# A change to a kernel

A Trainium2 kernel in raw Bass. Each change is traced through the code before it is run; then its result is given, and at the end why.

## The inputs

From the reference program:

~~~python
kernel_name = 'mk_hybrid_d1_jaxref_r8_e1bbb4'
~~~

The reference program's inputs, by name, type and shape:

~~~text
L0_attn_a_x: float32 [4, 512, 128]
L0_attn_a_Wq: float32 [128, 128]
L0_attn_a_bq: float32 [128]
L0_attn_a_Wk: float32 [128, 128]
L0_attn_a_bk: float32 [128]
L0_attn_a_Wv: float32 [128, 128]
L0_attn_a_bv: float32 [128]
L0_attn_a_Wo: float32 [128, 128]
L0_attn_a_bo: float32 [128]
L0_attn_b_Wqkv_w: float32 [3072, 128]
L0_attn_b_Wqkv_b: float32 [3072]
L0_attn_b_Wo_w: float32 [128, 1024]
L0_attn_b_Wo_b: float32 [128]
L0_attn_b_ghost: float32 [16]
L0_ffn_W_r: float32 [128, 128]
L0_ffn_W_k: float32 [128, 128]
L0_ffn_W_v: float32 [128, 128]
L0_ffn_mu_r: float32 [128]
L0_ffn_mu_k: float32 [128]
~~~

## The kernel

This version passes the check below. Parts that the changes do not touch are left out, as marked.

~~~python
from contextlib import ExitStack
import concourse.bass as bass
from concourse import mybir
F32 = mybir.dt.float32
F32R = mybir.dt.float32r
BF16 = mybir.dt.bfloat16
ALU = mybir.AluOpType
ACT = mybir.ActivationFunctionType
AX_X = mybir.AxisListType.X
P = 128
B = 4
S = 512
TILES = S // P
EPS = 1e-5
FLOAT_MAX = 3.0e38
HEADS = 16
HD_A = P // HEADS
GROUP = 4
GROUPS = HEADS // GROUP
BLK = GROUP * HD_A
SCALE_A = HD_A ** -0.5
STEPS = B * GROUPS
SEGS = 8
# ... lines 24 to 27 left out
HD_B = 64
PAIRS = HEADS // 2
SCALE_B = HD_B ** -0.5
CAUSAL = TILES * (TILES + 1) // 2 * P
ROW_AT = [P * i * (i + 1) // 2 for i in range(TILES + 1)]
SQ = 32
QUADS = P // SQ
SLOTS = 13
RUN = 2 * SLOTS * SQ
BLOCKS_IN = 16 * QUADS * QUADS
def nth(b, per, n):
    return max(b * per + n, 0)
LN_ORDER = [(0, b) for b in range(B)] + [(1, 0), (1, 1), (2, 0), (1, 2), (2, 1), (1, 3), (2, 2), (3, 0), (2, 3), (3, 1)] \
    + [(3, 2), (3, 3)]
LN_AT = {key: n for n, key in enumerate(LN_ORDER)}
class Chip:
# ... lines 44 to 47 left out
    def sems(self, *names):
        return [self.ctx.enter_context(self.nc.semaphore(n)) for n in names]
def memory(c):
    c.ps = c.ctx.enter_context(c.nc.psum_tensor("ps", [P, 8, 512], F32))
    c.x_res = c.sb("x_res", [P, B * TILES, P])
    c.ident = c.sb("ident", [P, P])
# ... lines 54 to 58 left out
    c.zero = c.sb("zero", [P, 1])
    c.minus_one = c.sb("minus_one", [P, 1])
    c.ln_carry = c.sb("ln_carry", [P, 1])
# ... lines 62 to 78 left out
    c.ghost = c.sb("ghost", [P, HEADS])
# ... lines 80 to 83 left out
    c.stats = c.sb("stats", [P, TILES, 6])
    c.mean_var = c.sb("mean_var", [P, TILES, 2])
# ... lines 86 to 99 left out
    c.a_tok = c.sb("a_tok", [P, TILES, P])
    c.a_chan = c.sb("a_chan", [P, S])
    c.xt = c.sb("xt", [P, S + 1])
    c.v_b = c.sb("v_b", [P, TILES, HEADS * HD_B])
    c.neg_max_b = c.sb("neg_max_b", [P, HEADS, TILES])
    c.sum_b = c.sb("sum_b", [P, HEADS, TILES])
    c.den_b = c.sb("den_b", [P, 2, TILES])
    c.inv_b = c.sb("inv_b", [P, 4, 2, TILES])
def semaphores(c):
    c.x0_loaded, c.ident_loaded, c.bias_loaded, c.bva_loaded = c.sems(
        "x0_loaded", "ident_loaded", "bias_loaded", "bva_loaded")
    c.ka_loaded, c.qa_loaded, c.va_loaded, c.x_loaded, c.boa_loaded, c.woa_loaded = c.sems(
        "ka_loaded", "qa_loaded", "va_loaded", "x_loaded", "boa_loaded", "woa_loaded")
    c.wb_loaded, c.later_loaded, c.out_stored = c.sems("wb_loaded", "later_loaded", "out_stored")
    c.ident_high, = c.sems("ident_high")
    c.w_hi, c.w_lo, c.set_const, c.wb_scaled, c.wb_high, c.wb_low = c.sems(
        "w_hi", "w_lo", "set_const", "wb_scaled", "wb_high", "wb_low")
    c.ln_stats, c.ln_mean, c.ln_eps, c.ln_rstd, c.ln_xn, c.ln_turned = c.sems(
        "ln_stats", "ln_mean", "ln_eps", "ln_rstd", "ln_xn", "ln_turned")
    c.xn_hi_ok, c.xn_lo_ok, c.x_bias = c.sems(
        "xn_hi_ok", "xn_lo_ok", "x_bias")
    c.n_ps, c.n_free, c.t_ps, c.t_free, c.oa_ps, c.oa_sb, c.oa_inv = c.sems(
        "n_ps", "n_free", "t_ps", "t_free", "oa_ps", "oa_sb", "oa_inv")
    c.ka_low, c.ka_ok, c.qa_low, c.qa_ok, c.m_hi, c.m_lo = c.sems(
        "ka_low", "ka_ok", "qa_low", "qa_ok", "m_hi", "m_lo")
    c.vb_ps, c.vb_ok, c.qb_ps, c.qb_hi, c.qb_lo, c.kb_ps = c.sems(
        "vb_ps", "vb_ok", "qb_ps", "qb_hi", "qb_lo", "kb_ps")
    c.kb_hi, c.kb_lo, c.s_ps, c.s_max, c.s_exp = c.sems(
        "kb_hi", "kb_lo", "s_ps", "s_max", "s_exp")
# ... lines 129 to 134 stand in the diff
    c.xt_ok, c.dx_ok, c.xr_ok, c.xk_ok, c.r_ps, c.k_ps = c.sems(
        "xt_ok", "dx_ok", "xr_ok", "xk_ok", "r_ps", "k_ps")
    c.r_tanh, c.k_relu, c.kact_ok, c.v_ps, c.gated_ok, c.f_added = c.sems(
        "r_tanh", "k_relu", "kact_ok", "v_ps", "gated_ok", "f_added")
def raw_weights(c):
# ... lines 140 to 143 left out
def first_loads_sync(c, sp, d):
    raw_ka, raw_qa, raw_va = raw_weights(c)
    sp.dma_start(c.x_res[:, 0:TILES, :], d["x"][0].rearrange("(t p) d -> p t d", p=P)).then_inc(c.x0_loaded, 16)
    sp.dma_start(raw_ka, d["wka"]).then_inc(c.ka_loaded, 16)
    sp.dma_start(raw_qa, d["wqa"]).then_inc(c.qa_loaded, 16)
    sp.dma_start(raw_va, d["wva"]).then_inc(c.va_loaded, 16)
    sp.dma_start(c.bva[:], d["bva"].partition_broadcast(P)).then_inc(c.bva_loaded, 16)
    sp.dma_start(c.boa[:], d["boa"].partition_broadcast(P)).then_inc(c.boa_loaded, 16)
    sp.dma_start(c.woa[:], d["woa"]).then_inc(c.woa_loaded, 16)
    for b in range(1, B):
        sp.dma_start(c.x_res[:, b * TILES:(b + 1) * TILES, :],
                     d["x"][b].rearrange("(t p) d -> p t d", p=P)).then_inc(c.x_loaded, 16)
def first_loads_scalar(c, act, d):
    act.dma_start(c.ident[:], d["ident"]).then_inc(c.ident_loaded, 16)
    for dst, src in ((c.bka[:], d["bka"]), (c.low_mask[:], d["low_mask"]), (c.bqa[:], d["bqa"])):
        act.dma_start(dst, src).then_inc(c.bias_loaded, 16)
def set_constants(c, pool):
    pool.memset(c.minus_half[:], -0.5).then_inc(c.set_const, 1)
    pool.memset(c.eps[:], EPS).then_inc(c.set_const, 1)
    pool.memset(c.zero[:], 0.0).then_inc(c.set_const, 1)
# ... lines 164 to 173 left out
def later_loads(c, sp, d):
    n = 0
    for dst, src in ((c.v_b[:].rearrange("p t n -> p (t n)")[:, 0:3 * HEADS * HD_B], d["wb"]),
                     (c.causal_mask[:, S - P:S], d["causal"]), (c.bqkb[:], d["bqkb"])):
        sp.dma_start(dst, src).then_inc(c.wb_loaded, 16)
    for dst, src in ((c.wr[:], d["wr"]), (c.wk[:], d["wk"]), (c.wv[:], d["wv"]), (c.mu[:], d["mu"]),
# ... lines 180 to 182 left out
        sp.dma_start(dst, src).then_inc(c.later_loaded, 16)
        n += 16
    sp.wait_ge(c.later_loaded, n)
def scale_later_weights(c, pool):
# ... lines 187 to 190 left out
    pool.tensor_scalar(raw[:, 0:n_q], raw[:, 0:n_q], SCALE_B, None, ALU.mult).then_inc(c.wb_scaled, 1)
    pool.tensor_scalar(c.bqkb[:, 0, :], c.bqkb[:, 0, :], SCALE_B, None, ALU.mult).then_inc(c.wb_scaled, 1)
    pool.memset(c.causal_mask[:, 0:S - P], 0.0).then_inc(c.wb_scaled, 1)
# ... lines 194 to 202 left out
def ln_statistics(c, dve, l, b):
    k = LN_AT[(l, b)]
    for t in range(TILES):
        dve.bn_stats(c.stats[:, t, :], c.x_res[:, bass.ds(b * TILES + t, 1), :]
                     .rearrange("p a d -> p (a d)")).then_inc(c.ln_stats, 1)
    dve.wait_ge(c.ln_eps, k)
    dve.wait_ge(c.ln_stats, nth(k, TILES, TILES))
    if k > 0:
        dve.wait_ge(c.ln_xn, TILES * k)
    dve.memset(c.ln_carry[:], 0.0)
    for t in range(TILES):
        dve.bn_aggr(c.mean_var[:, t, :], c.stats[:, t, :]).then_inc(c.ln_mean, 1)
def ln_normalise(c, dve, l, b):
# ... lines 216 to 218 left out
    for t in range(TILES):
        dve.tensor_scalar(c.xn[:, t, :], c.x_res[:, bass.ds(b * TILES + t, 1), :]
                          .rearrange("p a d -> p (a d)"), c.mean_var[:, t, 0:1], c.rstd[:, t:t + 1],
                          ALU.subtract, ALU.mult).then_inc(c.ln_xn, 1)
def ln_pool(c, pool, l, b):
    k = LN_AT[(l, b)]
    pool.wait_ge(c.ln_mean, nth(k, TILES, TILES))
    pool.tensor_tensor(c.var_eps[:], c.mean_var[:, :, 1], c.eps[:], ALU.add).then_inc(c.ln_eps, 1)
    pool.wait_ge(c.ln_eps, k + 1)
    pool.wait_ge(c.ln_xn, nth(k, TILES, 0))
    pool.tensor_tensor(c.rstd[:], c.var_eps[:], c.minus_half[:], ALU.pow).then_inc(c.ln_rstd, 1)
def ln_tensor(c, pe, l, b, bank):
    k = LN_AT[(l, b)]
    for t in range(TILES):
        pe.wait_ge(c.ln_xn, nth(k, TILES, t + 1))
        mm = pe.transpose(c.ps[:, bank, t * P:(t + 1) * P], c.xn[:, t, :], c.ident[:])
    mm.then_inc(c.ln_turned, 1)
# ... lines 236 to 240 left out
def add_bias(c, pool, l, b, bias):
    pool.wait_ge(c.ln_xn, TILES * (LN_AT[(l, b)] + 1))
    x_b = c.x_res[:, bass.ds(b * TILES, TILES), :]
    pool.tensor_tensor(x_b, x_b, bias[:].rearrange("p (a d) -> p a d", a=1).broadcast_to([P, TILES, P]),
                       ALU.add).then_inc(c.x_bias, 1)
class Mixing:
    def __init__(self, c, f, b):
        self.c, self.b, self.l, self.k = c, b, 2 * f + 1, f * B + b
        self.f, self.ln = f, LN_AT[(2 * f + 1, b)]
        if self.k < 2:
            flat, first = c.probs[:].rearrange("p s n -> p (s n)"), 10 * CAUSAL
        else:
            flat, first = c.v_a[:].rearrange("p b t h d -> p (b t h d)"), 0
        self.dx, self.xr, self.xk, self.gated, self.relu_k, self.k_act, self.tanh_r = \
            [flat[:, first + n * S:first + (n + 1) * S] for n in range(7)]
    def turn_input(self, pe, bank):
        pe.wait_ge(self.c.r_tanh, self.k)
        ln_tensor(self.c, pe, self.l, self.b, bank)
    def keys(self, pe, bank):
        c, k = self.c, self.k
        pe.wait_ge(c.gated_ok, k)
        pe.wait_ge(c.xk_ok, k + 1)
        pe.matmul(c.ps[:, bank, :], c.wk[:], self.xk, start=True, stop=True).then_inc(c.k_ps, 1)
    def receptance(self, pe, bank, shared=False):
        c, k = self.c, self.k
        pe.wait_ge(c.xt_ok, k + 1)
        pe.wait_ge(c.xr_ok, k + 1)
        if shared:
            pe.wait_ge(c.kact_ok, k + 1)
        for t in range(TILES):
            tok = slice(t * P, (t + 1) * P)
            mm = pe.matmul(c.ps[:, bank, tok], self.xr[:, tok], c.wr[:], start=True, stop=True)
        mm.then_inc(c.r_ps, 1)
    def values(self, pe, bank, shared=False):
        c, k = self.c, self.k
        pe.wait_ge(c.kact_ok, k + 1)
        if shared:
            pe.wait_ge(c.r_tanh, k + 1)
        for t in range(TILES):
            tok = slice(t * P, (t + 1) * P)
            mm = pe.matmul(c.ps[:, bank, tok], self.k_act[:, tok], c.wv[:], start=True, stop=True)
        mm.then_inc(c.v_ps, 1)
    def statistics(self, dve):
        if self.f == 0:
            dve.wait_ge(self.c.n_free, n_done("W", self.b))
        else:
            dve.wait_ge(self.c.b_added, self.b + 1)
        ln_statistics(self.c, dve, self.l, self.b)
    def normalise(self, engine):
        ln_normalise(self.c, engine, self.l, self.b)
    def reciprocal(self, pool):
        ln_pool(self.c, pool, self.l, self.b)
# ... lines 293 to 306 left out
    def rectified(self, dve, bank):
# ... lines 308 to 310 left out
        dve.tensor_scalar(self.relu_k, c.ps[:, bank, :], 0.0, None, ALU.max).then_inc(c.k_relu, 1)
    def squared(self, engine):
# ... lines 313 to 315 left out
        engine.tensor_tensor(self.k_act, self.relu_k, self.relu_k, ALU.mult).then_inc(c.kact_ok, 1)
    def rectify(self, act, bank):
        c, k = self.c, self.k
        act.wait_ge(c.k_ps, k + 1)
        act.wait_ge(c.kact_ok, k)
        act.activation(self.relu_k, c.ps[:, bank, :], ACT.Relu).then_inc(c.k_relu, 1)
# ... lines 322 to 326 left out
    def gate(self, dve, bank):
        c, k = self.c, self.k
        dve.wait_ge(c.r_tanh, k + 1)
        dve.wait_ge(c.v_ps, k + 1)
        dve.wait_ge(c.f_added, k)
        dve.scalar_tensor_tensor(out=self.gated, in0=self.tanh_r, scalar=1.0, in1=c.ps[:, bank, :],
                                 op0=ALU.add, op1=ALU.mult).then_inc(c.gated_ok, 1)
    def add(self, dve):
        c, k = self.c, self.k
        dve.wait_ge(c.gated_ok, k + 1)
        x_b = c.x_res[:, self.b * TILES:(self.b + 1) * TILES, :]
        dve.scalar_tensor_tensor(out=x_b, in0=self.gated.rearrange("p (t d) -> p t d", t=TILES),
                                 scalar=0.5, in1=x_b, op0=ALU.mult, op1=ALU.add).then_inc(c.f_added, 1)
    def keep_input(self, act, bank):
        c, k = self.c, self.k
        act.wait_ge(c.ln_turned, self.ln + 1)
        act.wait_ge(c.xr_ok, k)
        act.activation(c.xt[:, 1:S + 1], c.ps[:, bank, :], ACT.Copy).then_inc(c.xt_ok, 1)
    def receive(self, act, bank):
        c, k = self.c, self.k
        act.wait_ge(c.r_ps, k + 1)
        act.wait_ge(c.gated_ok, k)
        act.activation(self.tanh_r, c.ps[:, bank, :], ACT.Tanh, scale=0.5).then_inc(c.r_tanh, 1)
    def store(self, sp, out):
        sp.wait_ge(self.c.f_added, self.k + 1)
        sp.dma_start(out[self.b].rearrange("(t p) d -> p t d", p=P),
                     self.c.x_res[:, self.b * TILES:(self.b + 1) * TILES, :]).then_inc(self.c.out_stored, 16)
# ... lines 354 to 392 left out
def attention(c, d, out):
    nc, ps = c.nc, c.ps
    LAST = STEPS - 1
    ALL = B * PAIRS
    UNITS_OF_PAIR = 2 * TILES
    flat = c.probs[:].rearrange("p s n -> p (s n)")
    mix = [Mixing(c, f, b) for f in range(2) for b in range(B)]
# ... lines 400 to 415 left out
    def turned_of(s, i):
# ... lines 417 to 419 left out
        at = n % SEGS
# ... lines 421 to 423 left out
    def p_rows(i):
        return flat[:, 0:2 * CAUSAL].rearrange("p (a n) -> p a n", a=2)[:, :, ROW_AT[i]:ROW_AT[i + 1]]
    def squares(n):
        at = 2 * CAUSAL + (n % 2) * QUADS * RUN
        return flat[:, at:at + QUADS * RUN].rearrange("p (g r) -> p g r", g=QUADS)
    def turned(n):
        if n % 3 == 2:
            wide = c.q_stack[:].rearrange("p s n -> p (s n)").bitcast(F32)
            return wide[:, 0:QUADS * RUN].rearrange("p (g r) -> p g r", g=QUADS)
        at = 2 * CAUSAL + (2 + n % 3) * QUADS * RUN
        return flat[:, at:at + QUADS * RUN].rearrange("p (g r) -> p g r", g=QUADS)
    def blocks_in(n):
        return c.odd_in if n % 2 else c.even_in
    def out_at(n):
        return c.a_chan[:] if n % 2 else c.o_sb[:]
    inv_chan = c.pre[:, 1, :]
    def exchange(engine, n, g, parts=range(4)):
        engine.wait_ge(c.squares_ok, UNITS_OF_PAIR * (n + 1))
        wait(engine, c.ob_ps, n - 2)
        for h in parts:
            engine.dma_start(turned(n)[SQ * h:SQ * (h + 1), g, :], squares(n)[SQ * g:SQ * (g + 1), h, :])\
                  .then_inc(blocks_in(n), 16)
    VALUE_STEPS = (0, 1, 2, 4)
    OUT_STEP = 3
    def values_before(n):
        b, p = divmod(n, PAIRS)
        return 2 * TILES * b + 2 * sum(1 for v in VALUE_STEPS if v < p)
# ... lines 451 to 458 stand in the diff
        return v % TILES, v % (2 * TILES) // TILES
    def wait(engine, sem, count):
        if count > 0:
            engine.wait_ge(sem, count)
    with nc.Block() as block:
        @block.tensor
        def _(pe):
            def n_slot(*key):
                if key in N_LAST:
                    pe.wait_ge(c.n_free, N_AT[key])
                elif N_AT[key] >= 3:
                    pe.wait_ge(c.n_free, N_AT[key] - 2)
                return ps[:, n_bank(key), :]
            def t_slot(*key):
                if T_AT[key] >= 4:
# ... lines 474 to 476 left out
                    elif before[0] == "F":
                        pe.wait_ge(c.xt_ok, 1)
# ... lines 479 to 490 left out
            def project_values(b):
                out = n_slot("V", b)
                for t in range(TILES):
                    tok = slice(t * P, (t + 1) * P)
                    mm = three_passes(pe, out[:, tok], (c.xn_hi[:, tok], c.xn_lo[:, tok]), (c.wva_hi[:], c.wva_lo[:]))
                mm.then_inc(c.n_ps, 1)
            def turn_input(b):
                t_slot("LN", b)
                ln_tensor(c, pe, 0, b, t_bank(("LN", b)))
            def segment(s, i):
                turned = turned_of(s, i)
                for a in range(2):
# ... lines 503 to 510 left out
                    if turned is not None:
                        n, g, j, kt = turned
# ... lines 513 to 517 left out
            def turn_maxima(g):
# ... lines 519 to 521 left out
                for qt in range(TILES):
                    mm = pe.matmul(out[:, qt * P:(qt + 1) * P],
                                   c.max_cols[:, qt, :, :].rearrange("p j r -> p (j r)"), c.ident_r[:],
                                   start=False, stop=qt == TILES - 1)
                mm.then_inc(c.t_ps, 1)
            def times_values(g, kt):
# ... lines 528 to 532 left out
                pe.wait_ge(c.t_free, t_done("T", SEGS * g + 2 * kt + 1, 1))
                for j in range(GROUP):
                    mm = pe.matmul(ps[BLK * j:BLK * (j + 1), 7, :],
                                   c.v_a[:, b % 2, kt, GROUP * (g % GROUPS) + j, :], probs(j, kt),
                                   start=(kt == 0), stop=(kt == TILES - 1))
                mm.then_inc(c.oa_ps, 1)
            def turn_output(g):
                pe.wait_ge(c.oa_sb, g + 1)
                out = n_slot("O", g)
                for qt in range(TILES):
                    mm = pe.transpose(out[:, qt * P:(qt + 1) * P], c.o_sb[:, qt * P:(qt + 1) * P], c.ident[:])
                mm.then_inc(c.n_ps, 1)
            def turn_batch(b):
                pe.wait_ge(c.n_free, n_done("O", GROUPS * b + GROUPS - 1))
                out = ps[:, t_bank(("A", b)), :] if b == B - 1 else t_slot("A", b)
                for t in range(TILES):
                    mm = pe.transpose(out[:, t * P:(t + 1) * P], c.a_tok[:, t, :], c.ident[:])
                mm.then_inc(c.t_ps, 1)
            def output_product(b):
                pe.wait_ge(c.t_free, t_done("A", b))
                out = n_slot("W", b)
                for t in range(TILES):
                    mm = pe.matmul(out[:, t * P:(t + 1) * P], c.a_chan[:, t * P:(t + 1) * P], c.woa[:],
                                   start=True, stop=True)
                mm.then_inc(c.n_ps, 1)
# ... lines 558 to 594 left out
            def project_b(n, which, bank, done):
                col = which * HEADS * HD_B + (n % PAIRS) * P
                three_passes(pe, ps[:, bank, :], (c.wb_hi[:, col:col + P], c.wb_lo[:, col:col + P]),
                             (c.xn_hi[:], c.xn_lo[:])).then_inc(done, 1)
            def scores(n, i):
                w = (i + 1) * P
                q = slice(i * P, (i + 1) * P)
# ... lines 602 to 604 left out
                wait(pe, c.s_exp, UNITS_OF_PAIR * n + 2 * i - 2)
                for q_part, k_part in ((0, 2), (1, 2), (0, 3)):
                    for a in range(2):
                        rows = slice(HD_B * a, HD_B * (a + 1))
                        mm = pe.matmul(ps[:, 2 * (i % 2) + a, 0:w], part(n, q_part)[rows, q],
                                       part(n, k_part)[rows, 0:w],
                                       start=(q_part, k_part) == (0, 2), stop=(q_part, k_part) == (0, 3))
                mm.then_inc(c.s_ps, 1)
# ... lines 613 to 634 stand in the diff
                        h = (2 * n + a) % HEADS
                        first = (a * SLOTS + 4 * kt) * SQ
                        rows = slice(HD_B * a, HD_B * (a + 1))
                        out = ps[rows, 6, :].rearrange("p (g n) -> p g n", g=QUADS)[:, :, kt * SQ:P]
                        mm = pe.matmul(out, c.v_b[:, kt, h * HD_B:(h + 1) * HD_B],
                                       turned(n)[:, :, first:first + P - kt * SQ],
                                       start=(kt == 0), stop=(kt == TILES - 1))
                if kts[-1] == TILES - 1:
                    mm.then_inc(c.ob_ps, 1)
            def project_values_b(n, v):
                t, half = value_tile(v)
                tok = slice(t * P, (t + 1) * P)
                col = 2 * HEADS * HD_B + half * S
# ... lines 648 to 651 left out
                three_passes(pe, ps[:, value_bank(v), :], (c.xn_hi[:, tok], c.xn_lo[:, tok]),
                             (c.wb_hi[:, col:col + S], c.wb_lo[:, col:col + S])).then_inc(c.vb_ps, 1)
            def output_product_b(n):
                b, p = divmod(n, PAIRS)
                pe.wait_ge(c.o_normal, n + 1)
                if p == 0:
                    wait(pe, c.b_added, b)
                    pe.matmul(ps[:, 4, :], c.causal_mask[0:SQ, 0:P], c.causal_mask[0:SQ, :], start=True, stop=False)
                for t in range(TILES):
                    tok = slice(t * P, (t + 1) * P)
                    mm = pe.matmul(ps[:, 4, tok], out_at(n)[:, tok], c.wob[:, p, :],
                                   start=False, stop=(p == PAIRS - 1 and t == TILES - 1))
                mm.then_inc(c.wob_ps, 1)
            def all_values(n):
                times_values_b(n, range(TILES))
            def project_next(n):
                b, p = divmod(n, PAIRS)
                wait(pe, c.vb_ok, values_before(n))
                if p == PAIRS - 1:
                    pe.wait_ge(c.xn_lo_ok, B + b + 2)
                project_b(n + 1, 0, 7, c.qb_ps)
                m = mix[2 + (n - 1) // PAIRS]
                if p == 4:
                    pe.wait_ge(c.xt_ok, m.k + 1)
# ... lines 676 to 679 left out
                if p == 0 and n > 0:
                    pe.wait_ge(c.gated_ok, m.k + 1)
                project_b(n + 1, 1, 5, c.kb_ps)
            def last_steps():
# ... lines 684 to 725 left out
                pe.wait_ge(c.gated_ok, 2)
                pe.wait_ge(c.r_tanh, 2)
            def step_b(n):
# ... lines 729 to 746 left out
                else:
                    wait(pe, c.kb_lo, min(n + 2, ALL))
# ... lines 749 to 762 left out
                if n >= 4:
                    output_product_b(n - 4)
                if n >= 3:
                    turn_reciprocals(n - 3)
# ... lines 767 to 769 left out
            turn_input(0)
# ... lines 771 to 777 left out
            pe.wait_ge(c.woa_loaded, 16)
            pe.wait_ge(c.set_const, 8)
            pe.wait_ge(c.ident_high, 1)
            for s in range(STEPS):
                step(s)
# ... lines 783 to 806 stand in the diff
                j, qt = scores_of(s, i)
                if i == 0 and s >= 2:
                    dve.wait_ge(c.m_lo, s - 1)
                for a in range(2):
                    dve.wait_ge(c.n_ps, n_done("N", s, i, a))
                    dve.tensor_reduce(c.neg_max[:, s % 2, j + a, qt:qt + 1], ps[:, n_bank(("N", s, i, a)), :], AX_X,
                                      ALU.max, negate=True).then_inc(c.n_free, 1)
            def divide(g):
                at = BLK * (g % GROUPS)
                o = ps[:, n_bank(("O", g)), :].rearrange("p (t j d) -> p t j d", t=TILES, j=GROUP)
                dve.wait_ge(c.n_ps, n_done("O", g))
                dve.reciprocal(c.inv_a[:], o[:, :, :, HD_A]).then_inc(c.oa_inv, 1)
# ... lines 819 to 821 left out
                dve.tensor_tensor(c.a_tok[:, :, at:at + BLK].rearrange("p t (j d) -> p t j d", j=GROUP),
                                  o[:, :, :, 0:HD_A],
                                  c.inv_a[:].rearrange("p t (j a) -> p t j a", a=1)
                                  .broadcast_to([P, TILES, GROUP, HD_A]), ALU.mult).then_inc(c.n_free, 1)
            def keep_values(b):
# ... lines 827 to 829 left out
                dve.tensor_tensor(c.v_a[:, b % 2, :, :, 0:HD_A],
                                  ps[:, n_bank(("V", b)), :].rearrange("p (t h d) -> p t h d", t=TILES, h=HEADS),
                                  c.bva[:].rearrange("p (a h d) -> p a h d", a=1, h=HEADS)
                                  .broadcast_to([P, TILES, HEADS, HD_A]), ALU.add).then_inc(c.n_free, 1)
            def add_output(b):
                dve.wait_ge(c.n_ps, n_done("W", b))
                dve.wait_ge(c.x_bias, b + 1)
# ... lines 837 to 843 left out
            def stack_first_q():
                dve.wait_ge(c.t_free, t_done("Q", 0))
                dve.tensor_scalar(q_low(0), c.pre[:, 1, :], c.low_mask[:, 1:2], None, ALU.mult).then_inc(c.qa_low, 1)
# ... lines 847 to 867 left out
            def low(n, which, hi_ready, done, bank=7):
                dve.wait_ge(hi_ready, n + 1)
                dve.scalar_tensor_tensor(out=part(n, 2 * which + 1), in0=ps[:, bank, :],
                                         scalar=c.bqkb[:, which, n % PAIRS:n % PAIRS + 1],
                                         in1=part(n, 2 * which).bitcast(F32),
                                         op0=ALU.add, op1=ALU.subtract).then_inc(done, 1)
            def maxima_b(n, i):
                w = (i + 1) * P
                dve.wait_ge(c.s_ps, TILES * n + i + 1)
                if i == 0:
                    wait(dve, c.s_exp, UNITS_OF_PAIR * (n - PAIRS + 1))
                for a in range(2):
                    h = (2 * n + a) % HEADS
                    s = ps[:, 2 * (i % 2) + a, 0:w]
                    dve.tensor_tensor_reduce(out=s, in0=s, in1=c.causal_mask[:, S - w:S], scale=-1.0,
                                             scalar=FLOAT_MAX, op0=ALU.add, op1=ALU.min,
                                             accum_out=c.neg_max_b[:, h, i:i + 1]).then_inc(c.s_max, 1)
            def turn_squares(n, i):
                dve.wait_ge(c.s_exp, UNITS_OF_PAIR * n + 2 * i + 2)
                if i == 0:
                    wait(dve, blocks_in(n), BLOCKS_IN * (n // 2))
                for a in range(2):
# ... lines 890 to 904 stand in the diff
                dve.wait_ge(c.vb_ps, v + 1)
                wait(dve, c.ob_ps, PAIRS * b if half else PAIRS * b - PAIRS // 2)
                dve.tensor_tensor(c.v_b[:, kt, half * S:(half + 1) * S], ps[:, value_bank(v), :],
                                  c.bvb[:, half * S:(half + 1) * S], ALU.add).then_inc(c.vb_ok, 1)
            def add_output_b(b):
                dve.wait_ge(c.wob_ps, PAIRS * (b + 1))
                dve.wait_ge(c.x_bias, B + b + 1)
                x_b = c.x_res[:, b * TILES:(b + 1) * TILES, :]
                dve.tensor_tensor(x_b, ps[:, 4, :].rearrange("p (t d) -> p t d", t=TILES), x_b, ALU.add)\
                   .then_inc(c.b_added, 1)
            def input_low_b(b, bank=7):
                dve.wait_ge(c.xn_hi_ok, B + b + 1)
                dve.tensor_tensor(c.xn_lo[:], ps[:, bank, :], c.xn_hi[:].bitcast(F32), ALU.subtract)\
                   .then_inc(c.xn_lo_ok, 1)
            def last_steps():
# ... lines 920 to 936 left out
                mix[1].gate(dve, 1)
                mix[1].add(dve)
                low(0, 1, c.kb_hi, c.kb_lo, 2)
                mix[2].statistics(dve)
            def step_b(n):
                b, p = divmod(n, PAIRS)
                m = mix[2 + b]
                maxima_b(n, 0)
                if n == 0:
                    divide(LAST)
                if n >= 1:
                    turn_squares(n - 1, 3)
                maxima_b(n, 1)
# ... lines 950 to 960 stand in the diff
                if p == 7:
                    m.gate(dve, 5)
# ... lines 963 to 969 stand in the diff
                    if b + 1 < B:
                        dve.wait_ge(c.f_added, b + 2)
                        ln_statistics(c, dve, 2, b + 1)
                if p == 4:
# ... lines 974 to 980 stand in the diff
            dve.tensor_copy(c.ident_r[:], c.ident[:]).then_inc(c.ident_high, 1)
            dve.wait_ge(c.x0_loaded, 16)
            ln_statistics(c, dve, 0, 0)
            dve.wait_ge(c.ka_loaded, 16)
            split_weights(c, dve, c.wka_hi[:], c.wka_lo[:], raw_ka, 1)
# ... lines 986 to 993 left out
            dve.wait_ge(c.x_loaded, (B - 1) * 16)
            dve.wait_ge(c.bva_loaded, 16)
            dve.wait_ge(c.set_const, 8)
            for s in range(STEPS):
                step(s)
# ... lines 999 to 1015 stand in the diff
            def keep_k(n):
                act.wait_ge(c.t_ps, t_done("K", n))
                act.wait_ge(c.ka_ok, n)
                act.activation(c.pre[:, 0, :], ps[:, t_bank(("K", n)), :], ACT.Identity,
                               bias=c.bka[:, n % GROUPS:n % GROUPS + 1]).then_inc(c.t_free, 1)
# ... lines 1021 to 1025 left out
            def set_maxima(g):
                act.wait_ge(c.t_ps, t_done("M", g))
                act.activation(q_turned(g), ps[:, t_bank(("M", g)), :], ACT.Copy).then_inc(c.t_free, 1)
            def exponentials(s, i):
# ... lines 1030 to 1032 left out
                n, g, j, kt = turned
                if g >= 1:
                    act.wait_ge(c.oa_ps, TILES * (g - 1) + kt + 1)
# ... lines 1036 to 1039 left out
            def keep_output(g):
# ... lines 1041 to 1043 left out
                act.activation(c.o_sb[:], ps[:, 7, :], ACT.Copy).then_inc(c.oa_sb, 1)
            def keep_turned(b):
# ... lines 1046 to 1048 left out
                act.activation(c.a_chan[:], ps[:, t_bank(("A", b)), :], ACT.Copy).then_inc(c.t_free, 1)
            def input_high(b):
# ... lines 1051 to 1054 left out
                act.activation(c.xn_hi[:], ps[:, t_bank(("LN", b)), :], ACT.Copy).then_inc(c.xn_hi_ok, 1)
# ... lines 1056 to 1079 left out
            def high(n, which, ps_ready, done, bank=7):
                act.wait_ge(ps_ready, n + 1)
                wait(act, c.s_ps, TILES * (n - 1))
                act.activation(part(n, 2 * which), ps[:, bank, :], ACT.Identity,
                               bias=c.bqkb[:, which, n % PAIRS:n % PAIRS + 1]).then_inc(done, 1)
            def exponentials_b(n, i):
# ... lines 1086 to 1088 left out
                wait(act, c.squares_ok, UNITS_OF_PAIR * (n - 1) + 2 * (i + 1))
                if i == 0:
                    wait(act, c.den_ok, n - PAIRS + 1)
                for a in range(2):
                    h = (2 * n + a) % HEADS
                    act.wait_ge(c.s_max, UNITS_OF_PAIR * n + 2 * i + a + 1)
                    act.activation(p_rows(i)[:, a, :], ps[:, 2 * (i % 2) + a, 0:w], ACT.Exp,
                                   scale=-1.0, bias=c.neg_max_b[:, h, i:i + 1], accum_out=c.sum_b[:, h, i:i + 1])\
# ... lines 1097 to 1104 stand in the diff
                act.activation(out_at(n).rearrange("p (t g q) -> p t g q", t=TILES, g=QUADS),
                               ps[:, 6, :].rearrange("p (g t q) -> p t g q", g=QUADS, t=TILES), ACT.Copy)\
                   .then_inc(c.ob_sb, 1)
            def input_high_b(b, bank=7):
                act.wait_ge(c.ln_turned, LN_AT[(2, b)] + 1)
                if b == 0:
                    act.wait_ge(c.t_ps, t_done("Q", LAST))
                    act.wait_ge(c.n_ps, n_done("V", B - 1))
                else:
                    act.wait_ge(c.vb_ps, 2 * TILES * b)
                    act.wait_ge(c.kb_ps, PAIRS * b)
                act.activation(c.xn_hi[:], ps[:, bank, :], ACT.Copy).then_inc(c.xn_hi_ok, 1)
# ... lines 1117 to 1142 left out
            def step_b(n):
# ... lines 1144 to 1163 left out
                if p == 6:
                    if b + 1 < B:
                        input_high_b(b + 1)
                    m.receive(act, 5)
                if p == 7 and b == B - 1:
                    mix[6].keep_input(act, 7)
                if n >= 3:
                    keep_reciprocals(n - 3)
# ... lines 1172 to 1178 left out
            for n in range(2):
                keep_k(n)
                keep_q(n)
            for s in range(STEPS):
                step(s)
# ... lines 1184 to 1201 stand in the diff
        def _(sp):
# ... lines 1203 to 1210 stand in the diff
                mix[B + b].store(sp, out)
            sp.wait_ge(c.out_stored, B * 16)
        @block.gpsimd
        def _(pool):
            def split_maxima(g):
# ... lines 1216 to 1223 left out
            def masked(which, low):
                return (low, c.pre[:, which, :], c.low_mask[:, which:which + 1].broadcast_to([P, S]), ALU.mult)
# ... lines 1226 to 1266 left out
            def widen_reciprocals(n):
                heads = slice((2 * n) % HEADS, (2 * n) % HEADS + 2)
                pool.wait_ge(c.s_exp, UNITS_OF_PAIR * (n + 1))
                wait(pool, c.wide_ok, n)
                pool.tensor_tensor(c.den_b[:], c.sum_b[:, heads, :],
                                   c.ghost[:, heads].rearrange("p (a b) -> p a b", b=1)
                                   .broadcast_to([P, 2, TILES]), ALU.add).then_inc(c.den_ok, 1)
                pool.wait_ge(c.den_ok, n + 1)
                pool.tensor_tensor(c.inv_b[:, n % 4, :, :], c.den_b[:],
                                   c.minus_one[:].rearrange("p (a b) -> p a b", a=1).broadcast_to([P, 2, TILES]),
                                   ALU.pow).then_inc(c.inv_ok, 1)
                pool.wait_ge(c.inv_ok, n + 1)
                wait(pool, c.r_turned, n)
                pool.tensor_tensor(c.a_tok[:].rearrange("p t (a d) -> p t a d", a=2),
                                   c.inv_b[:, n % 4, :, :].rearrange("p a (t d) -> p t a d", d=1)
                                   .broadcast_to([P, TILES, 2, HD_B]),
                                   c.zero[:].rearrange("p (a b d) -> p a b d", a=1, b=1)
                                   .broadcast_to([P, TILES, 2, HD_B]), ALU.add).then_inc(c.wide_ok, 1)
            def divide_output(n):
                pool.wait_ge(c.ob_sb, n + 1)
                pool.wait_ge(c.r_sb, n + 1)
                pool.tensor_tensor(out_at(n), out_at(n), inv_chan, ALU.mult).then_inc(c.o_normal, 1)
# ... lines 1289 to 1303 left out
            for n in range(1, ALL):
                b, p = divmod(n, PAIRS)
                m = mix[2 + b]
                if n >= 4:
                    divide_output(n - 4)
                if n >= 3:
                    widen_reciprocals(n - 3)
                if n == 1:
                    m.reciprocal(pool)
                    m.normalise(pool)
# ... lines 1314 to 1317 left out
                        ln_normalise(c, pool, 2, b + 1)
                if p == 5 and b + 1 < B:
                    add_bias(c, pool, 2, b + 1, c.bob)
                if p == 6:
                    mix[3 + b].reciprocal(pool)
# ... lines 1323 to 1333 stand in the diff
        c = Chip(nc, ctx)
        memory(c)
        semaphores(c)
        attention(c, d, out)
def kernel(**inputs):
# ... lines 1339 to 1375 left out
~~~

## The check

Each version is built for the chip and then run in the instruction-level simulator with its race detector on. The run must end, and the outputs must be finite and agree with the reference within bounds. A version can fail by a data race, a semaphore race, a deadlock, NaN or inf, wrong values, a read of memory that it has not written, or a refusal by the build. The simulator fills memory that was never written with NaN and refuses most reads of bytes that still belong to an earlier tile.

## Change 1, to the kernel above

~~~diff
--- before.py
+++ after.py
@@ -129,6 +129,8 @@
     c.den_ok, c.inv_ok, c.r_turned, c.r_sb, c.o_normal = c.sems(
         "den_ok", "inv_ok", "r_turned", "r_sb", "o_normal")
     c.wide_ok, = c.sems("wide_ok")
+    c.end_turned, c.end_dve, c.end_act, c.end_den, c.end_inv, c.end_wide = c.sems(
+        "end_turned", "end_dve", "end_act", "end_den", "end_inv", "end_wide")
     c.squares_ok, c.even_in, c.odd_in = c.sems("squares_ok", "even_in", "odd_in")
     c.ob_ps, c.ob_sb, c.wob_ps, c.b_added = c.sems(
         "ob_ps", "ob_sb", "wob_ps", "b_added")
@@ -451,8 +453,23 @@
     def values_for(n):
         b, p = divmod(n, PAIRS)
         return 2 * TILES * b + (TILES if p < PAIRS // 2 else 2 * TILES)
+    END = ALL - 3
     def r_bank(n):
-        return 6 if n < ALL - 3 else 7
+        return 6 if n < END else (7, 5, 2)[n - END]
+    def last_turned(which):
+        at = 2 * CAUSAL + QUADS * RUN + S * which
+        return flat[:, at:at + S]
+    def last_block(a, k):
+        bank, at = {0: (a, 0), 1: (2 + a, 0), 2: (4, 2 * P * a), 3: (2 + a, 3 * P)}[k]
+        return last_turned(bank)[:, at:at + S - P * k]
+    def wide_at(n):
+        at = 2 * CAUSAL + 3 * QUADS * RUN + S * (n - END)
+        return flat[:, at:at + S]
+    def recip_at(n):
+        if n < END:
+            return inv_chan
+        at = 2 * CAUSAL + 3 * QUADS * RUN + S * (3 + n - END)
+        return flat[:, at:at + S] if n < ALL - 1 else last_turned(5)
     def value_bank(v):
         return 7 if v % 2 else 5
     def value_tile(v):
@@ -613,22 +630,29 @@
             def turn_reciprocals(n):
                 if r_bank(n) == 6:
                     pe.wait_ge(c.ob_sb, n + 1)
+                elif n == END:
+                    pe.wait_ge(c.xt_ok, mix[6].k + 1)
+                elif n == END + 1:
+                    pe.wait_ge(c.end_dve, 2)
                 else:
-                    wait(pe, c.r_sb, n)
-                    pe.wait_ge(c.xt_ok, mix[6].k + 1)
-                pe.wait_ge(c.wide_ok, n + 1)
+                    pe.wait_ge(c.end_act, 2)
+                if n < END:
+                    pe.wait_ge(c.wide_ok, n + 1)
+                else:
+                    pe.wait_ge(c.end_wide, n - END + 1)
                 for t in range(TILES):
-                    mm = pe.transpose(ps[:, r_bank(n), t * P:(t + 1) * P], c.a_tok[:, t, :], c.ident[:])
+                    wide = c.a_tok[:, t, :] if n < END else wide_at(n)[:, t * P:(t + 1) * P]
+                    mm = pe.transpose(ps[:, r_bank(n), t * P:(t + 1) * P], wide, c.ident[:])
                 mm.then_inc(c.r_turned, 1)
             def times_values_b(n, kts):
                 if kts[0] == 0:
                     pe.wait_ge(c.vb_ok, values_for(n))
                     if n == 0:
                         pe.wait_ge(c.n_free, n_done("W", B - 1))
-                    if n > 0 and r_bank(n - 1) == 6:
-                        pe.wait_ge(c.r_sb, n)
+                    if n > END:
+                        pe.wait_ge(c.o_normal, n)
                     else:
-                        wait(pe, c.ob_sb, n)
+                        wait(pe, c.r_sb, n)
                     pe.wait_ge(blocks_in(n), BLOCKS_IN * (n // 2 + 1))
                 for kt in kts:
                     for a in range(2):
@@ -783,24 +807,51 @@
             last_steps()
             for n in range(ALL):
                 step_b(n)
-            all_values(ALL - 3)
-            output_product_b(ALL - 4)
-            turn_reciprocals(ALL - 3)
+            def turn_last(i, k, a):
+                bank, at = {0: (a, i * P), 1: (2 + a, (i - 1) * P), 2: (5, 2 * P * a + (i - 2) * P), 3: (2 + a, 3 * P)}[k]
+                return pe.transpose(ps[:, bank, at:at + P], p_rows(i)[:, a, k * P:(k + 1) * P], c.ident[:])
+            def last_values():
+                n = ALL - 1
+                pe.wait_ge(c.end_dve, 3)
+                pe.wait_ge(c.end_act, 2)
+                for kt in range(TILES):
+                    for a in range(2):
+                        h = (2 * n + a) % HEADS
+                        mm = pe.matmul(ps[HD_B * a:HD_B * (a + 1), 0, kt * P:S], c.v_b[:, kt, h * HD_B:(h + 1) * HD_B],
+                                       last_block(a, kt), start=(kt == 0), stop=(kt == TILES - 1))
+                mm.then_inc(c.ob_ps, 1)
+            all_values(END)
             pe.wait_ge(c.s_exp, UNITS_OF_PAIR * ALL - 2)
-            mix[6].keys(pe, 1)
-            mix[6].receptance(pe, 0)
-            all_values(ALL - 2)
-            turn_reciprocals(ALL - 2)
-            output_product_b(ALL - 3)
-            mix[6].values(pe, 1)
-            output_product_b(ALL - 2)
+            pe.wait_ge(c.gated_ok, mix[5].k + 1)
+            for a in range(2):
+                for i in range(3):
+                    turn_last(i, 0, a)
+                turn_last(2, 2, a)
+            pe.wait_ge(c.s_exp, UNITS_OF_PAIR * ALL)
+            turn_last(3, 0, 0).then_inc(c.end_turned, 1)
+            turn_last(3, 0, 1).then_inc(c.end_turned, 1)
+            turn_last(3, 2, 0)
+            turn_last(3, 2, 1).then_inc(c.end_turned, 1)
+            for a in range(2):
+                for i in range(1, TILES):
+                    turn_last(i, 1, a)
+                turn_last(3, 3, a).then_inc(c.end_turned, 1)
+            turn_reciprocals(END)
+            output_product_b(END - 1)
+            all_values(END + 1)
+            turn_reciprocals(END + 1)
+            last_values()
             turn_reciprocals(ALL - 1)
-            all_values(ALL - 1)
+            output_product_b(END)
+            mix[6].keys(pe, 7)
+            output_product_b(END + 1)
+            mix[6].receptance(pe, 1)
             output_product_b(ALL - 1)
-            mix[7].turn_input(pe, 0)
-            mix[7].keys(pe, 1)
+            mix[6].values(pe, 3)
+            mix[7].turn_input(pe, 6)
+            mix[7].keys(pe, 5)
             mix[7].receptance(pe, 0)
-            mix[7].values(pe, 1)
+            mix[7].values(pe, 2)
         @block.vector
         def _(dve):
             def maxima(s, i):
@@ -890,15 +941,39 @@
                     to = squares(n).rearrange("p g (a s q) -> p a s g q", a=2, s=SLOTS)[:, a, bass.ds(i, i + 1, step=3), :, :]
                     dve.transpose(to, p_rows(i)[:, a, :].rearrange("p (k g q) -> p k g q", g=QUADS, q=SQ))\
                        .then_inc(c.squares_ok, 1)
-            def divide_last():
-                n = ALL - 1
+            def last_reciprocals(n):
+                heads = slice((2 * n) % HEADS, (2 * n) % HEADS + 2)
+                slot = c.inv_b[:, n % 4, :, :]
+                dve.wait_ge(c.s_exp, UNITS_OF_PAIR * (n + 1))
+                dve.wait_ge(c.wide_ok, n - 3)
+                dve.tensor_tensor(slot, c.sum_b[:, heads, :],
+                                  c.ghost[:, heads].rearrange("p (a b) -> p a b", b=1)
+                                  .broadcast_to([P, 2, TILES]), ALU.add).then_inc(c.end_den, 1)
+                dve.wait_ge(c.end_den, n - END + 1)
+                dve.reciprocal(slot, slot).then_inc(c.end_inv, 1)
+                dve.wait_ge(c.end_inv, n - END + 1)
+                dve.wait_ge(c.ob_ps, END)
+                dve.tensor_tensor(wide_at(n).rearrange("p (t a d) -> p t a d", t=TILES, a=2),
+                                  slot.rearrange("p a (t d) -> p t a d", d=1).broadcast_to([P, TILES, 2, HD_B]),
+                                  c.zero[:].rearrange("p (a b d) -> p a b d", a=1, b=1)
+                                  .broadcast_to([P, TILES, 2, HD_B]), ALU.add).then_inc(c.end_wide, 1)
+            def divide_last(n):
                 dve.wait_ge(c.ob_ps, n + 1)
                 dve.wait_ge(c.r_sb, n + 1)
                 dve.wait_ge(c.wob_ps, n - 1)
-                dve.tensor_tensor(out_at(n).rearrange("p (t g q) -> p t g q", t=TILES, g=QUADS),
-                                  ps[:, 6, :].rearrange("p (g t q) -> p t g q", g=QUADS, t=TILES),
-                                  inv_chan.rearrange("p (t g q) -> p t g q", t=TILES, g=QUADS), ALU.mult)\
-                   .then_inc(c.o_normal, 1)
+                if n == END:
+                    dve.wait_ge(c.o_normal, n)
+                if n < ALL - 1:
+                    dve.tensor_tensor(out_at(n).rearrange("p (t g q) -> p t g q", t=TILES, g=QUADS),
+                                      ps[:, 6, :].rearrange("p (g t q) -> p t g q", g=QUADS, t=TILES),
+                                      recip_at(n).rearrange("p (t g q) -> p t g q", t=TILES, g=QUADS), ALU.mult)\
+                       .then_inc(c.o_normal, 1)
+                else:
+                    dve.tensor_tensor(out_at(n), ps[:, 0, :], recip_at(n), ALU.mult).then_inc(c.o_normal, 1)
+            def keep_last(count, bank, which):
+                dve.wait_ge(c.end_turned, count)
+                dve.wait_ge(c.odd_in, BLOCKS_IN * (PAIRS * B // 2 - 1))
+                dve.tensor_copy(last_turned(which), ps[:, bank, :]).then_inc(c.end_dve, 1)
             def keep_values_b(v):
                 kt, half = value_tile(v)
                 b = v // (2 * TILES)
@@ -950,11 +1025,13 @@
                 if n + 1 < ALL:
                     low(n + 1, 0, c.qb_hi, c.qb_lo)
                     low(n + 1, 1, c.kb_hi, c.kb_lo, 5)
-                turn_squares(n, 0)
+                if n < ALL - 1:
+                    turn_squares(n, 0)
                 if p == 4 and b > 0:
                     add_output_b(b - 1)
                 maxima_b(n, 2)
-                turn_squares(n, 1)
+                if n < ALL - 1:
+                    turn_squares(n, 1)
                 if p in VALUE_STEPS:
                     for v in (0, 1):
                         keep_values_b(values_before(n) + v)
@@ -963,7 +1040,8 @@
                 if p == 6 and b + 1 < B:
                     input_low_b(b + 1)
                 maxima_b(n, 3)
-                turn_squares(n, 2)
+                if n < ALL - 1:
+                    turn_squares(n, 2)
                 if n == 0:
                     add_output(B - 1)
                 if p == 3:
@@ -974,7 +1052,7 @@
                     m.mixed(dve)
                 if p == 5:
                     mix[3 + b].statistics(dve)
-                if p == 7:
+                if p == 7 and b + 1 < B:
                     m.add(dve)
             raw_ka, raw_qa, raw_va = raw_weights(c)
             dve.wait_ge(c.ident_loaded, 16)
@@ -999,17 +1077,25 @@
             last_steps()
             for n in range(ALL):
                 step_b(n)
-            turn_squares(ALL - 1, 3)
+            last_reciprocals(END)
+            last_reciprocals(END + 1)
+            keep_last(1, 0, 0)
+            keep_last(3, 5, 4)
+            keep_last(5, 3, 3)
+            divide_last(END)
+            last_reciprocals(ALL - 1)
+            mix[5].add(dve)
+            divide_last(END + 1)
             mix[6].mixed(dve)
-            mix[6].gate(dve, 1)
-            mix[6].add(dve)
-            divide_last()
+            divide_last(ALL - 1)
             add_output_b(B - 1)
             mix[7].statistics(dve)
+            mix[6].gate(dve, 3)
             mix[7].normalise(dve)
+            mix[6].add(dve)
             mix[7].difference(dve)
             mix[7].mixed(dve)
-            mix[7].gate(dve, 1)
+            mix[7].gate(dve, 2)
             mix[7].add(dve)
         @block.scalar
         def _(act):
@@ -1097,8 +1183,13 @@
                        .then_inc(c.s_exp, 1)
             def keep_reciprocals(n):
                 act.wait_ge(c.r_turned, n + 1)
-                wait(act, c.o_normal, n)
-                act.activation(inv_chan, ps[:, r_bank(n), :], ACT.Copy).then_inc(c.r_sb, 1)
+                if n < END:
+                    wait(act, c.o_normal, n)
+                act.activation(recip_at(n), ps[:, r_bank(n), :], ACT.Copy).then_inc(c.r_sb, 1)
+            def keep_last(count, bank, which):
+                act.wait_ge(c.end_turned, count)
+                act.wait_ge(c.odd_in, BLOCKS_IN * (PAIRS * B // 2 - 1))
+                act.activation(last_turned(which), ps[:, bank, :], ACT.Copy).then_inc(c.end_act, 1)
             def keep_output_b(n):
                 act.wait_ge(c.ob_ps, n + 1)
                 wait(act, c.wob_ps, n - 1)
@@ -1184,18 +1275,15 @@
             last_steps()
             for n in range(ALL):
                 step_b(n)
-            keep_output_b(ALL - 3)
-            exchange(act, ALL - 1, 2)
-            exchange(act, ALL - 1, 3)
-            keep_reciprocals(ALL - 3)
-            mix[6].rectify(act, 1)
+            keep_last(2, 1, 1)
+            keep_last(4, 2, 2)
+            for n in range(END, ALL):
+                keep_reciprocals(n)
+            mix[6].rectify(act, 7)
             mix[6].square(act)
-            mix[6].receive(act, 0)
-            keep_output_b(ALL - 2)
-            keep_reciprocals(ALL - 2)
-            keep_reciprocals(ALL - 1)
-            mix[7].keep_input(act, 0)
-            mix[7].rectify(act, 1)
+            mix[6].receive(act, 1)
+            mix[7].keep_input(act, 6)
+            mix[7].rectify(act, 5)
             mix[7].square(act)
             mix[7].receive(act, 0)
         @block.sync
@@ -1203,8 +1291,9 @@
             first_loads_sync(c, sp, d)
             later_loads(c, sp, d)
             for n in range(ALL):
-                for g in range(QUADS - 1 if n + 1 < ALL else QUADS - 2):
-                    exchange(sp, n, g)
+                if n + 1 < ALL:
+                    for g in range(QUADS - 1):
+                        exchange(sp, n, g)
                 if n == 3 * PAIRS + 2:
                     mix[4].store(sp, out)
             for b in range(1, B):
@@ -1323,11 +1412,6 @@
                     mix[3 + b].normalise(pool)
             divide_output(ALL - 4)
             mix[6].difference(pool)
-            widen_reciprocals(ALL - 3)
-            divide_output(ALL - 3)
-            widen_reciprocals(ALL - 2)
-            widen_reciprocals(ALL - 1)
-            divide_output(ALL - 2)
             mix[7].reciprocal(pool)
 def build(nc, d, out):
     with ExitStack() as ctx:
~~~

### Trace

Step 1. Hunks in order.
- Semaphores: six new names, `end_turned` to `end_wide`.
- Addresses: `END` = 29. `r_bank` gives 7, 5, 2 for n = 29, 30, 31. New views of `flat`: `last_turned`, `last_block`, `wide_at`, `recip_at`.
- PE `turn_reciprocals` and `times_values_b`: waits and source altered.
- PE tail: pair 31 is transposed on PE into banks 0, 1, 2, 3, 5; `last_values` writes bank 0; mixing 6 and 7 get other banks.
- DVE: `last_reciprocals`, `divide_last(n)`, `keep_last`; no `turn_squares(31, ·)`; `mix[5].add` moves to the tail.
- ACT: `keep_last`, new `keep_reciprocals`; tail `keep_output_b` and exchanges dropped.
- SP: no exchange for n = 31. Pool: the tail's widen and divide calls for 29 to 31 dropped.

Step 2. Do the new views overlap live data? CAUSAL = 1280, RUN = 832, QUADS*RUN = 3328. Squares lie at 2560 (even) and 5888 (odd), `turned` at 9216 (n%3=0) and 12544 (n%3=1), ending at 15872. `last_turned(0..5)` covers 5888 to 8960, inside the odd squares slot. `wide_at` covers 12544 to 14080; `recip_at(29)` and `recip_at(30)` cover 14080 to 15104; `recip_at(31)` is 8448 to 8960. They are mutually disjoint, and `p_rows` ends at 2560. `Mixing` 5 to 7 live in `v_a`.

Step 3. Is the odd squares slot dead when it is overwritten? Its last user is n = 29, read by exchange DMAs. Both `keep_last` functions wait for `odd_in` at 256*15 = 3840. Odd pairs 1 to 29 number 15, each 16 DMAs of 16, so 3840 is the full total and no partial completion meets it. `recip_at(31)` is written by ACT after its own `keep_last` wait. Closed by `dve.wait_ge(c.odd_in, ...)` and its ACT twin.

Step 4. Is the 12544 slot dead? Its last occupant is `turned(28)`, since 31 is no longer exchanged. `last_reciprocals` waits for `ob_ps` 29, the end of the values product for 28. ACT writes `recip_at(29)` after `r_turned` 30, which follows `end_wide` 1 and so inherits that order.

Step 5. Pair 31 transposes: are the banks free? The first group writes banks 0, 1, 5 after `s_exp` 254, meaning exponentials for i = 0, 1, 2 are done; i = 2 was the last score in banks 0 and 1. Bank 5's last reader is `m.gate(dve, 5)` of `mix[5]`; `gated_ok` 6 is awaited. Banks 2 and 3 and `p_rows(3)` are touched only after `s_exp` 256. `end_turned` runs 1: bank 0 full, 2: bank 1, 3: bank 5, 4: bank 2, 5: bank 3. The copies wait for exactly 1, 3, 5 on DVE and 2, 4 on ACT. No bank receives another PE write after its count until the later reuses. The skill's PSUM page makes any two engines in one bank and quadrant an error; these counts keep them apart.

Step 6. Is the layout right? Key tile 0 sits in bank a at i*128; key tile 1 in bank 2+a at (i-1)*128; tile 2 in bank 5 at 256a+(i-2)*128; tile 3 in bank 2+a at 384. `last_block` reads k=0 [0:512], k=1 [0:384], k=2 [256a:256a+256], k=3 [384:512], out columns kt*128 to 512. Widths 512, 384, 256, 128 match. Copies: 0→0, 1→1, 2→2, 3→3, bank 5→4. Start flags clear separate quadrants for a = 0 and 1, and kt = 0 covers all columns.

Step 7. Reciprocals. For 29, 30, 31 the inverse slots are 1, 2, 3; old occupants 25, 26, 27 are released by `wide_ok` 26, 27, 28 = n-3. Pool still widens up to 28, so `wide_ok` reaches 29. The in-place chain waits `end_den` and `end_inv`, which covers the same-engine read-after-write that the Trainium skill's VectorE page warns about. `ghost` and `sum_b` are used as in the Pool version. The widened layout (t a d) matches `a_tok`'s.

Step 8. Reciprocal banks. 29 → bank 7 after `xt_ok` 7 (`mix[6].keep_input` read it). 30 → bank 5 after `end_dve` 2, the second DVE copy, which is bank 5. 31 → bank 2 after `end_act` 2, which is the copy of bank 2. All agree with the tail's order.

Step 9. Bank 6 and `o_normal`. Values for 29 wait `r_sb` 29, as bank 6 held reciprocal 28. Values for 30 wait `o_normal` 30. Pool raises it to 29 with `divide_output(28)`; `divide_last(29)` waits for 29 before its own increment, so two engines cannot mix their counts. Output buffers: `a_chan` for 29 needs `wob_ps` 28, `o_sb` for 30 needs 29, `a_chan` for 31 needs 30; `n - 1` each time. Pair 31 uses token order, since bank 0 was never exchanged into (g t q) order.

Step 10. Could the engines lock? PE: values 29, transposes, reciprocal 29 (`end_wide` 1), product 28 (Pool), values 30 (needs divide 29), reciprocal 30, `last_values`, reciprocal 31, product 29. DVE: reciprocals 29 and 30 need only `s_exp` 248 and `ob_ps` 29; copies need PE's transposes; divide 29 needs `ob_ps` 30 and `r_sb` 30, both earlier on PE and ACT. Reciprocal 31 needs `s_exp` 256. Divide 30 needs `wob_ps` 29, issued before values 30. `mix[6].mixed` follows, before PE's `keys`, which waits `xk_ok` 7. Divide 31 needs `wob_ps` 30, product 29, before `keys`. No cycle.

Step 11. Later bank reuse. `keys` 6 in bank 7: `o_normal` 30 implies `r_sb` 30, the ACT read. Receptance bank 1 and values bank 3: covered by `end_act` 2 and `end_dve` 3 in `last_values`. Mixing 7: bank 6 after `o_normal` 31, bank 5 after `r_sb` 31 through `o_normal` 31, banks 0 and 2 after `o_normal` 32. Every one precedes on PE.

Step 12. Moved `add` and `gate`. `mix[5].add` still runs before `mix[6].gate`, which waits `f_added` 6; the stores wait for `f_added` themselves. `mix[6].gate` waits `v_ps` 7; PE issues that after product 31, which depends on divide 31, earlier on DVE. `mix[7].turn_input` needs `r_tanh` 7 from ACT and `ln_xn` from the later normalise, neither blocked. The waits inside `mixed`, `difference` and `ln_normalise` are left out; the call order over them stays consistent.

Step 13. Removed consumers. `squares_ok` now ends at 248; exponential (31, 3) asks 240+8 = 248, and exchange 30 asks 248. `den_ok` is asked at most 31-7 = 24. `ob_sb` ends at 29, enough for `divide_output(28)`. The printed lists hold 84 semaphores, under the 256 on the core, of which some are reserved.

Step 14. No fault stands. The riskiest access is writing `last_turned` over the odd squares, closed by the `odd_in` wait at 3840. The forecast is a pass, with residual doubt over unprinted step and mixing lines.

Verdict before the run: it passes the check (chance of passing: 86 in 100).

### Result

The version passed the check. It also gave the right result on a Trainium2 chip.

## Why change 1 passed

A near version failed with a semaphore race:

~~~text
SemaphoreRace: DVE (I-6242) increments semaphore 158:wide_ok from 29 to 30 and is not ordered after PE (I-4131)'s wait for it >= 29, which can be met by Pool (I-9896) (incremented it to 29) and also by this update: on hardware the wait may pass after either.
~~~

From that version to this one (the hunks that bear on the fault; 3 others are left out):

~~~diff
--- before.py
+++ after.py
@@ -130,6 +130,6 @@
         "den_ok", "inv_ok", "r_turned", "r_sb", "o_normal")
     c.wide_ok, = c.sems("wide_ok")
-    c.end_turned, c.end_dve, c.end_act, c.end_den, c.end_inv = c.sems(
-        "end_turned", "end_dve", "end_act", "end_den", "end_inv")
+    c.end_turned, c.end_dve, c.end_act, c.end_den, c.end_inv, c.end_wide = c.sems(
+        "end_turned", "end_dve", "end_act", "end_den", "end_inv", "end_wide")
     c.squares_ok, c.even_in, c.odd_in = c.sems("squares_ok", "even_in", "odd_in")
     c.ob_ps, c.ob_sb, c.wob_ps, c.b_added = c.sems(
@@ -637,5 +637,8 @@
                 else:
                     pe.wait_ge(c.end_act, 2)
-                pe.wait_ge(c.wide_ok, n + 1)
+                if n < END:
+                    pe.wait_ge(c.wide_ok, n + 1)
+                else:
+                    pe.wait_ge(c.end_wide, n - END + 1)
                 for t in range(TILES):
                     wide = c.a_tok[:, t, :] if n < END else wide_at(n)[:, t * P:(t + 1) * P]
@@ -957,5 +957,5 @@
                                   slot.rearrange("p a (t d) -> p t a d", d=1).broadcast_to([P, TILES, 2, HD_B]),
                                   c.zero[:].rearrange("p (a b d) -> p a b d", a=1, b=1)
-                                  .broadcast_to([P, TILES, 2, HD_B]), ALU.add).then_inc(c.wide_ok, 1)
+                                  .broadcast_to([P, TILES, 2, HD_B]), ALU.add).then_inc(c.end_wide, 1)
             def divide_last(n):
                 dve.wait_ge(c.ob_ps, n + 1)
~~~

The easiest place to break was the widened-reciprocal count. Pool raises `wide_ok` for pairs up to 28, to 29. The tail adds a second producer, DVE, in `last_reciprocals`. The near version also ended that chain with `.then_inc(c.wide_ok, 1)`. Its message says DVE's increment from 29 to 30 is not ordered after PE's wait for 29, which Pool's increment to 29 can also meet. PE's wait is very likely `pe.wait_ge(c.wide_ok, n + 1)` at n = 28.

Apart from `end_den` and `end_inv`, which DVE raises itself, its waits for pair 29 are `s_exp` 240, `wide_ok` 26 and `ob_ps` 29. None requires Pool's 29th increment or PE's wait on it. An early DVE increment could therefore stand in for Pool's, and PE would transpose `a_tok` before Pool had filled it (not run).

This version gives DVE `end_wide`, and PE waits on it with `n - END + 1` for pairs 29 to 31, so `wide_ok` has Pool alone as producer. `o_normal` is still raised by two engines, but `if n == END:` / `dve.wait_ge(c.o_normal, n)` holds DVE until Pool's 29 are in.

The rule comes from the message: a wait must not be reachable by an increment from another engine that the wait does not count and that is ordered neither after the wait nor after the increments that the wait counted.

The trace in hindsight. The forecast was right. Steps 5, 8 and 11 close the bank reuse and step 9 closes the shared `o_normal`; these decided it. The count the near version broke got only step 7's "`wide_ok` reaches 29": no step asked what would happen if DVE raised it too, and step 14 named the `odd_in` wait as riskiest instead.

Step 10 is false in "reciprocals 29 and 30 need only `s_exp` 248 and `ob_ps` 29": they also wait for `wide_ok` 26 and 27, and pair 29 needs `s_exp` 240. The absence of a cycle survives.

Step 13 is false in "`den_ok` is asked at most 31-7 = 24": that is ACT's wait, while Pool's `pool.wait_ge(c.den_ok, n + 1)` in `widen_reciprocals` asks 29 at n = 28. Pool's own 29 increments meet it, so the conclusion survives. Step 2's "mutually disjoint" holds only for the views as used, since `recip_at(31)` is `last_turned(5)` itself.

The numbers 3840, 248 and 84 recount correctly. Steps 12 and 13 rested partly on left-out lines (`mixed`, `difference`, where `keep_output_b` is called); the pass settles those doubts for the check, and the chip gave the right result.

To carry over. When a tail moves part of a counted stage from one engine to another, check every wait on that semaphore: either the new engine gets its own semaphore, or, for each wait, its increments that the wait does not count must be ordered after that wait or after the increments that the wait counted.
